# Alternating the expert down-projection output between two PSUM banks for the later routing groups

A Trainium2 kernel in raw Bass, reviewed for correctness before it was run.

## The reference

~~~python
import numpy as np
import jax
import jax.numpy as jnp
def _softmax(x, axis=-1):
    return jax.nn.softmax(x, axis=axis)
def _gelu(x):
    return jax.nn.gelu(x, approximate=True)
def _silu(x):
    return jax.nn.silu(x)
def _sigmoid(x):
    return jax.nn.sigmoid(x)
def _layernorm(x, axis=-1, eps=1e-05):
    m = jnp.mean(x, axis=axis, keepdims=True)
    v = jnp.var(x, axis=axis, keepdims=True)
    return (x - m) / jnp.sqrt(v + eps)
def _scatter_add(tgt, idx, src, axis=0):
    return tgt.at[idx].add(src)
def _segment_sum(src, seg, n):
    return jax.ops.segment_sum(src, seg, n)
kernel_name = 'mk_sandwich_d1_jaxref_r8_4c7486'
def setup_inputs(seed: int=0):
    np.random.seed(seed)
    _w = jnp.asarray
    def _L0_attn_setup():
        import jax, jax.numpy as jnp
        import numpy as np
        Bsz, L, D, N = (2, 256, 128, 16)
        LN_EPS = 1e-05
        key = jax.random.key(seed)
        ks = jax.random.split(key, 5)
        A_log = -jnp.broadcast_to(jnp.log(jnp.arange(1, N + 1, dtype=jnp.float32))[None, :], (D, N))
        return {'x': jax.random.normal(ks[0], (Bsz, L, D), jnp.float32), 'W_dt': jax.random.normal(ks[1], (D, D), jnp.float32) * 0.02, 'b_dt': jnp.zeros((D,), jnp.float32), 'W_B': jax.random.normal(ks[2], (N, D), jnp.float32) * 0.02, 'W_C': jax.random.normal(ks[3], (N, D), jnp.float32) * 0.02, 'D_param': jnp.ones((D,), jnp.float32), 'A_log': A_log, 'gamma': jnp.ones((D,), jnp.float32), 'beta': jnp.zeros((D,), jnp.float32)}
    _L0_attn_in = _L0_attn_setup()
    def _L0_ffn_setup():
        import jax, jax.numpy as jnp
        import numpy as np
        B, S, D, H, E = (2, 256, 128, 512, 8)
        TOP_K = 2
        key = jax.random.key(seed)
        ks = jax.random.split(key, 5)
        scale = 0.02
        return {'x': jax.random.normal(ks[0], (B, S, D), dtype=jnp.float32), 'gate_w': jax.random.normal(ks[1], (D, E), dtype=jnp.float32) * scale, 'gate_b': jnp.zeros((E,), dtype=jnp.float32), 'w1': jax.random.normal(ks[2], (E, D, H), dtype=jnp.float32) * scale, 'b1': jnp.zeros((E, H), dtype=jnp.float32), 'w2': jax.random.normal(ks[3], (E, H, D), dtype=jnp.float32) * scale, 'b2': jnp.zeros((E, D), dtype=jnp.float32)}
    _L0_ffn_in = _L0_ffn_setup()
    _d = {'L0_attn_x': _L0_attn_in['x'], 'L0_attn_W_dt': _L0_attn_in['W_dt'], 'L0_attn_b_dt': _L0_attn_in['b_dt'], 'L0_attn_W_B': _L0_attn_in['W_B'], 'L0_attn_W_C': _L0_attn_in['W_C'], 'L0_attn_D_param': _L0_attn_in['D_param'], 'L0_attn_A_log': _L0_attn_in['A_log'], 'L0_attn_gamma': _L0_attn_in['gamma'], 'L0_attn_beta': _L0_attn_in['beta'], 'L0_ffn_gate_w': _L0_ffn_in['gate_w'], 'L0_ffn_gate_b': _L0_ffn_in['gate_b'], 'L0_ffn_w1': _L0_ffn_in['w1'], 'L0_ffn_b1': _L0_ffn_in['b1'], 'L0_ffn_w2': _L0_ffn_in['w2'], 'L0_ffn_b2': _L0_ffn_in['b2']}
    _x0 = _d['L0_attn_x']
    _d['L0_attn_x'] = jax.random.normal(jax.random.fold_in(jax.random.key(seed), 1), (8, 512, 128), dtype=_x0.dtype)
    del _x0
    return _d
def reference(L0_attn_x, L0_attn_W_dt, L0_attn_b_dt, L0_attn_W_B, L0_attn_W_C, L0_attn_D_param, L0_attn_A_log, L0_attn_gamma, L0_attn_beta, L0_ffn_gate_w, L0_ffn_gate_b, L0_ffn_w1, L0_ffn_b1, L0_ffn_w2, L0_ffn_b2):
    def _L0_attn_ref(x, W_dt, b_dt, W_B, W_C, D_param, A_log, gamma, beta):
        import jax, jax.numpy as jnp
        import numpy as np
        Bsz, L, D, N = (2, 256, 128, 16)
        LN_EPS = 1e-05
        residual = x
        mu = jnp.mean(x, axis=-1, keepdims=True)
        var = jnp.var(x, axis=-1, keepdims=True)
        xn = (x - mu) * jax.lax.rsqrt(var + LN_EPS) * gamma + beta
        dt = jax.nn.softplus(xn @ W_dt.T + b_dt)
        A = -jnp.exp(A_log)
        B_in = xn @ W_B.T
        C_in = xn @ W_C.T
        A_bar = jnp.exp(dt[..., None] * A)
        Bx = dt[..., None] * B_in[:, :, None, :] * xn[..., None]
        def step(h, inputs):
            a_t, bx_t, c_t = inputs
            h = a_t * h + bx_t
            y_t = jnp.einsum('bn,bdn->bd', c_t, h)
            return (h, y_t)
        h0 = jnp.zeros((x.shape[0], D, N), x.dtype)
        _, ys = jax.lax.scan(step, h0, (jnp.transpose(A_bar, (1, 0, 2, 3)), jnp.transpose(Bx, (1, 0, 2, 3)), jnp.transpose(C_in, (1, 0, 2))))
        y = jnp.transpose(ys, (1, 0, 2)) + D_param * residual
        return y
    def _L0_ffn_ref(x, gate_w, gate_b, w1, b1, w2, b2):
        import jax, jax.numpy as jnp
        import numpy as np
        B, S, D, H, E = (2, 256, 128, 512, 8)
        TOP_K = 2
        gate_logits = jnp.einsum('bsd,de->bse', x, gate_w) + gate_b
        gate_weights = jax.nn.softmax(gate_logits, axis=-1)
        topk_values, topk_indices = jax.lax.top_k(gate_weights, TOP_K)
        hidden = jax.nn.relu(jnp.einsum('bsd,edh->bseh', x, w1) + b1)
        expert_out = jnp.einsum('bseh,ehd->bsed', hidden, w2) + b2
        sel = jnp.take_along_axis(expert_out, topk_indices[..., None], axis=2)
        return jnp.sum(topk_values[..., None] * sel, axis=2)
    x = L0_attn_x
    x = x + _layernorm(_L0_attn_ref(_layernorm(x, axis=-1), L0_attn_W_dt, L0_attn_b_dt, L0_attn_W_B, L0_attn_W_C, L0_attn_D_param, L0_attn_A_log, L0_attn_gamma, L0_attn_beta), axis=-1)
    x = x + _layernorm(_L0_ffn_ref(_layernorm(x, axis=-1), L0_ffn_gate_w, L0_ffn_gate_b, L0_ffn_w1, L0_ffn_b1, L0_ffn_w2, L0_ffn_b2), axis=-1)
    return x
_drawn_inputs = setup_inputs
def setup_inputs(seed=0):
    import zlib
    import numpy as np
    out = dict(_drawn_inputs(seed))
    spreads = {'L0_attn_b_dt': (0.0, 0.1),
     'L0_attn_D_param': (1.0, 0.2),
     'L0_attn_gamma': (1.0, 0.2),
     'L0_attn_beta': (0.0, 0.1),
     'L0_ffn_gate_b': (0.0, 0.1),
     'L0_ffn_b1': (0.0, 0.1),
     'L0_ffn_b2': (0.0, 0.1)}
    factors = {}
    for name, (base, spread) in spreads.items():
        noise = np.random.default_rng([zlib.crc32(name.encode()), seed]).standard_normal(out[name].shape)
        drawn = base * np.exp(spread * noise) if base else spread * noise
        out[name] = jnp.asarray(drawn.astype(out[name].dtype))
    for name, factor in factors.items():
        out[name] = (out[name] * factor).astype(out[name].dtype)
    return out
~~~

## The kernel before

This version passed the check below.

Parts that the change does not touch are left out, as marked.

~~~python
from contextlib import ExitStack
import concourse.bass as bass
from concourse import mybir
F32 = mybir.dt.float32
F32R = mybir.dt.float32r
BF16 = mybir.dt.bfloat16
I32 = mybir.dt.int32
U32 = mybir.dt.uint32
ALU = mybir.AluOpType
ACT = mybir.ActivationFunctionType
AX = mybir.AxisListType
P = 128
EPS = 1e-5
SEQS, T, D, N = 8, 512, 128, 16
E, HID, TOPK = 8, 512, 2
K = T // P
HC = HID // P
PAIRS = N // 2
CHUNK = 4
NC = N // CHUNK
GROUPS = (2, 2, 2, 2)
KM = K * max(GROUPS)
GROUP_OF = [g for g, n in enumerate(GROUPS) for _ in range(n)]
FIRST = [sum(GROUPS[:g]) for g in range(len(GROUPS))]
LAST = [sum(GROUPS[:g + 1]) - 1 for g in range(len(GROUPS))]
TILES = [n * K * TOPK + E - 1 for n in GROUPS]
TILE0 = [sum(TILES[:g]) for g in range(len(GROUPS) + 1)]
ALL_TILES = TILE0[-1]
SENT = len(GROUPS) - 1
SENT_ROWS = GROUPS[SENT] * T
NOWHERE = 1e6
TM = max(TILES)
SETS = 2
NX2 = 4
NW = 5
BATCH = 4
NB = 2
NMIX = 2
NYG = 2
NH = 3
NCH = 2
NA = 5
NU = 2
NBR = 4
NLATE = NU + 1
NHID = 2
NHT = 3
OUTS = 2
NO = 3
WCOLS = HID + HC
TOP_LINKS, SECOND_LINKS, START_LINKS, SLOT_LINKS = 8, 6, 9, 4
def cut(size):
    return [(g, TILE0[g] + j, min(size, n - j)) for g, n in enumerate(TILES) for j in range(0, n, size)]
LOADS = cut(BATCH)
STORES = cut(OUTS)
LOAD_OF = {q + j: m for m, (_, q, n) in enumerate(LOADS) for j in range(n)}
FIRST_SENT = min(m for m, (g, _, _) in enumerate(LOADS) if g == SENT)
SENT_STORES = [m for m, (g, _, _) in enumerate(STORES) if g == SENT]
STORE_OF = {q + j: m for m, (_, q, n) in enumerate(STORES) for j in range(n)}
END = SEQS * PAIRS
COST = {
    "stats": 1.3, "shift_all": 0.3, "gx": 0.72, "drive": 0.62, "scan": 1.16, "y_stats": 1.3, "x1": 2.45, "y_shift": 0.2,
    "gate_bias": 0.45, "softmax": 2.0, "second": 2.05, "starts": 2.4, "slots": 1.8, "mix": 3.6,
    "mix_shift": 0.4,
    "scales_all": 0.9, "norm": 1.6, "norm_u": 1.6, "skip_copy": 0.6, "channels": 0.7, "rows": 0.62, "spread": 0.4, "softplus": 2.7,
    "decay": 0.65, "y_scale": 0.6, "x1_scale": 1.4, "x2": 1.6, "gate_copy": 0.6, "gate_exp": 1.2, "weigh_copy": 0.5,
    "mix_scale": 0.6, "result": 1.6, "tile_copy": 0.6, "tile_relu": 1.12, "tile_keep": 0.4,
    "turn": 0.46, "turn_u": 0.46, "states": 0.9, "delta": 0.9, "reduce": 0.9, "gate_turn": 0.46, "gate_logits": 0.9,
    "count": 0.5, "weigh_turn": 0.46, "bias_mix": 0.9, "tile_turn": 0.46, "tile_pick": 0.05, "tile_up": 0.94, "tile_down": 0.94,
    "dt_add": 1.3, "norm_first": 0.9, "delta_first": 0.5, "dt_first": 0.65, "weigh": 2.4, "scatter": 1.27, "gather": 1.27, "add": 0.7,
    "weights_2": 0.4, "clear": 0.4, "rows_out": 0.4, "b_spread": 0.4, "tile_weights": 0.7, "tile_load": 0.4, "tile_store": 0.4,
# ... lines 72 to 74 left out
LANDING = 2.4
MOVES = {"weights_2": 7.2, "clear": 4.0, "rows_out": 0.15, "spread": 2.65, "b_spread": 1.4, "tile_weights": 0.85, "tile_load": 1.0,
         "store": 0.5, "scatter": 0.3, "gather": 0.3, "tile_store": 0.5, "tile_send": 0.3, "yg_load": 1.0}
HOP = 0.18
URGENCY = {
    "weights_2": 19.5, "clear": 5, "stats": 25, "scales_all": 4, "shift_all": 13, "norm": 25.5, "norm_first": 11.5,
    "turn": 21.5, "channels": 12, "states": 10, "rows": 12, "rows_out": 0, "delta": 5.5, "delta_first": 21.5,
    "softplus": 3, "gx": 7.5, "norm_u": 16.5, "turn_u": 25, "skip_copy": 22.5, "spread": 14.5, "b_spread": 9.5,
    "drive": 23.5, "decay": 5.5, "scan": 20.5, "weigh": 16, "reduce": 26.5, "y_stats": 13, "y_scale": 18, "x1": 5.5,
    "x1_scale": 25, "y_shift": 6.5, "x2": 13.5, "gate_turn": 22, "gate_copy": 1, "gate_logits": 3.5, "gate_bias": 14,
    "gate_exp": 13.5, "softmax": 8, "second": 20.5, "count": 9, "starts": 14.5, "slots": 6.5, "scatter": 15.5,
    "id_shift": 14.5, "id_set": 28, "tile_ids": 7, "tile_load": 27, "tile_turn": 26.5, "tile_copy": 28,
    "tile_weights": 12.5, "tile_pick": 7, "tile_up": 45.5, "tile_relu": 36, "tile_down": 12, "tile_keep": 4,
    "tile_send": 0, "tile_store": 12.5, "weigh_turn": 33, "weigh_copy": 22.5, "yg_load": 29.5, "gather": 22.5,
    "bias_mix": 23.5, "mix": 25, "mix_scale": 20.5, "mix_shift": 7, "result": 26, "add": 0, "store": 2.5, "dt_add": 7.5,
    "dt_first": 5,
}
WARM, WARM_UP, HEAD_WARM, TURN_WARM = 0.26, 16.0, 14, 2
BUSY_UNTIL = {"DVE": 6.1, "ACT": 6.4, "PE": 7.0, "POOL": 2.7, "SP": 8.5}
PAIR_READS = ("gx", "softmax", "second", "starts", "slots", "y_shift")
POOL_READS = ("weigh", "dt_add")
ROW_DMA, ROW_GAP = ("scatter", "gather", "tile_send"), 1.3
ON = {
    "DVE": "norm_first dt_first stats shift_all gx drive scan y_stats x1 gate_bias softmax second starts slots y_shift mix mix_shift add tile_ids id_shift",
    "ACT": "id_set scales_all norm norm_u skip_copy channels rows softplus decay y_scale x1_scale x2 gate_copy gate_exp weigh_copy "
           "mix_scale result tile_copy tile_relu tile_keep",
    "PE": "turn turn_u states delta delta_first reduce gate_turn gate_logits count weigh_turn bias_mix tile_turn tile_pick tile_up tile_down",
    "POOL": "dt_add weigh scatter gather tile_send",
    "SP": "weights_2 clear rows_out b_spread spread tile_weights tile_load tile_store yg_load store",
}
ENGINE = {kind: engine for engine, kinds in ON.items() for kind in kinds.split()}
def tasks(alone):
    todo = {}
    def at(kind, i, part, *after):
        todo[kind, i, part] = (URGENCY[kind], [a for a in after if a in todo or a[1] >= 0])
    def scan_of(n):
        return ("scan", n, 1)
    def dt_of(b):
        return ("dt_add" if b else "dt_first", b, 0)
    def before(n, h, far):
        return (2 * n + h - far) // 2, (2 * n + h - far) % 2
    at("weights_2", 0, 0, scan_of(2 * PAIRS), *(("clear", i, 0) for i in range(SETS)))
    for i in range(SETS):
        at("clear", i, 0, scan_of(4 + 4 * i))
    for b in range(1, SEQS):
        at("stats", b, 0)
    at("scales_all", 0, 0, *(("stats", b, 0) for b in range(1, SEQS)))
    at("shift_all", 0, 0, ("scales_all", 0, 0))
    for b in range(SEQS):
        n0 = PAIRS * b
        due = scan_of(n0 - PAIRS)
        if b:
            at("norm", b, 0, ("shift_all", 0, 0), due)
        else:
            at("norm_first", 0, 0)
        at("turn", b, 0, ("norm" if b else "norm_first", b, 0))
        at("channels", b, 0, ("turn", b, 0), ("gx", b - 2, 0))
        at("states", b, 0, ("channels", b, 0))
        at("rows", b, 0, ("states", b, 0), ("rows_out", b - 2, 0))
        at("rows_out", b, 0, ("rows", b, 0), ("b_spread", n0 - PAIRS - 1, 0), ("spread", b - 2, NC - 1))
        if b:
            at("delta", b, 0, ("rows", b, 0))
        else:
            at("delta_first", 0, 0, ("states", 0, 0))
        at("softplus", b, 0, ("delta" if b else "delta_first", b, 0), *([dt_of(b - 1)] if b else []))
        at(*dt_of(b), ("softplus", b, 0), ("decay", n0 - PAIRS - 1, 1))
        at("gx", b, 0, dt_of(b), ("drive", n0 - 1, 1))
# ... lines 142 to 163 left out
        at("gate_exp", b, 0, ("gate_bias", b, 0))
    at("y_shift", 0, 0, ("x1", SEQS - 1, 0))
    for g in range(len(GROUPS)):
        at("softmax", g, 0, *(("gate_exp", b, 0) for b in range(FIRST[g], LAST[g] + 1)))
# ... lines 168 to 171 left out
        for b in range(FIRST[g], LAST[g] + 1):
            for r in range(TOPK * K):
                at("scatter", b, r, ("slots", g, 0), ("clear", g % SETS, 0),
                   *([("id_shift" if r >= K else "id_set", b, 0)] if g == SENT else []),
                   *(("tile_load", m, 0) for m, (gg, _, _) in enumerate(LOADS) if gg == g - SETS))
            if g == SENT:
                at("id_set", b, 0, *(("scatter", b - NX2, r) for r in range(TOPK * K)))
                at("id_shift", b, 0, *(("scatter", b, r) for r in range(K)))
        for m, (gg, q, n) in enumerate(LOADS):
            if gg == g:
                if g == SENT:
                    at("tile_ids", m, 0, ("tile_load", m, 0))
                at("tile_load", m, 0, ("tile_turn", m - NB, 0), *([("tile_ids", m - NB, 0)] if LOADS[m - NB][0] == SENT else []),
                   *(("scatter", b, r) for b in range(FIRST[g], LAST[g] + 1) for r in range(TOPK * K)))
                at("tile_turn", m, 0, ("tile_load", m, 0), ("tile_copy", m - 1, 0))
                at("tile_copy", m, 0, ("tile_turn", m, 0),
                   *([("tile_up", LOADS[m - NB][1] + LOADS[m - NB][2] - 1, 0)] if m >= NB else []))
        for q in range(TILE0[g], TILE0[g + 1]):
            at("tile_weights", q, 0, ("slots", g, 0), ("tile_relu", q - NW, 0))
            at("tile_pick", q, 0, ("slots", g, 0), ("tile_turn", LOAD_OF[q], 0), ("tile_up", q - 1, 0))
            at("tile_up", q, 0, ("tile_copy", LOAD_OF[q], 0), ("tile_weights", q, 0), ("tile_up", q - 1, 0),
               *((("tile_relu", q - NLATE - NHID, 0), scan_of(END - 1)) if q >= alone else (("tile_relu", q - NHID, 0),)))
            at("tile_relu", q, 0, ("tile_up", q, 0), ("tile_down", q - NHT, 0))
            m = STORE_OF[q]
            at("tile_down", q, 0, ("tile_relu", q, 0), ("tile_pick", q, 0), ("tile_keep", m - 1, 0), ("weights_2", 0, 0),
               ("tile_down", q - 1, 0))
            if q == STORES[m][1] + STORES[m][2] - 1:
                kept = [("tile_send", STORES[m - NO][1] + j, 0) for j in range(STORES[m - NO][2])] if m - NO in SENT_STORES else [
                    ("tile_store", m - NO, 0)]
                at("tile_keep", m, 0, ("tile_down", q, 0), *kept)
                if g == SENT:
                    for j in range(STORES[m][2]):
                        at("tile_send", STORES[m][1] + j, 0, ("tile_keep", m, 0), ("tile_ids", LOAD_OF[STORES[m][1] + j], 0))
                else:
                    at("tile_store", m, 0, ("tile_keep", m, 0))
        for b in range(FIRST[g], LAST[g] + 1):
            at("weigh_turn", b, 0, ("slots", g, 0), ("bias_mix", b - 2, 0))
            at("weigh_copy", b, 0, ("weigh_turn", b, 0))
            if g == SENT:
                at("yg_load", b, 0, ("weigh", END - 1, 0), *(("tile_send", q, 0) for q in range(TILE0[g], TILE0[g + 1])))
            for r in range(TOPK * K if g != SENT else 0):
                at("gather", b, r, *([("weigh", END - 1, 0)] if b >= NYG else []),
                   *(("tile_store", m, 0) for m, (gg, _, _) in enumerate(STORES) if gg == g))
            at("bias_mix", b, 0, ("weigh_copy", b, 0), ("store", b - NMIX, 0), ("slots", len(GROUPS) - 1, 0),
               *([("yg_load", b, 0)] if g == SENT else (("gather", b, r) for r in range(TOPK * K))))
            at("mix", b, 0, ("bias_mix", b, 0), ("slots", len(GROUPS) - 1, 0))
            at("mix_scale", b, 0, ("mix", b, 0))
            at("mix_shift", b, 0, ("mix_scale", b, 0), ("y_shift", 0, 0))
            at("result", b, 0, ("mix_shift", b, 0))
            at("add", b, 0, ("result", b, 0))
            at("store", b, 0, ("add", b, 0))
    return todo
MISC_USE = {"turn": "channels", "states": "rows", "delta": "softplus", "turn_u": "skip_copy", "gate_turn": "gate_copy",
            "gate_logits": "gate_bias", "count": "starts", "weigh_turn": "weigh_copy", "bias_mix": "mix", "tile_turn": "tile_copy"}
# ... lines 226 to 340 left out
def program(nc, x, w_dt_t, w_bc_t, b_dt, d_param, a_log, gamma, beta, gate_w, gate_b, w1_rows, w2, b2, out):
    slots_in = [nc.dram_tensor(f"slots_in{i}", [TM * P, D + 1], F32, kind="Internal").ap() for i in range(SETS)]
    slots_out = [nc.dram_tensor(f"slots_out{g}", [n * P, D], F32, kind="Internal").ap() for g, n in enumerate(TILES) if g != SENT]
    yg_dram = nc.dram_tensor("yg_dram", [TOPK * SENT_ROWS + TILES[SENT] * P, D], F32, kind="Internal").ap()
    rows_dram = [nc.dram_tensor(f"rows_dram{i}", [2 * N, T], F32, kind="Internal").ap() for i in range(2)]
    x_in = x.rearrange("b (k p) d -> b p k d", p=P)
    x_out = out.rearrange("b (k p) d -> b p k d", p=P)
    with ExitStack() as ctx:
        def sb(name, shape, dt=F32):
            return ctx.enter_context(nc.sbuf_tensor(name, shape, dt))
        def bank(name, n=1):
            return ctx.enter_context(nc.psum_tensor(name, [P, 512 * n], F32))
# ... lines 353 to 460 left out
        names = """pool_set dve_set small small_w small_a w2_in decay_exp decay_set zero_set stats moments logs scales
# ... lines 462 to 466 left out
            mix_scale shift_half mix_shift result_ready out_ready tile_turned tile_ready tile_hid hid_t_ready
            tile_out tile_copied clear_set y_shifted id_ready id_shifted dst_ready""".split()
        s = {n: ctx.enter_context(nc.semaphore(n)) for n in names}
        x_loaded = [ctx.enter_context(nc.semaphore(f"x_loaded{i}")) for i in range(SEQS)]
        rows_stored = [ctx.enter_context(nc.semaphore(f"rows_stored{i}")) for i in range(2)]
        b_loaded = [ctx.enter_context(nc.semaphore(f"b_loaded{i}")) for i in range(NBR)]
        c_loaded = [ctx.enter_context(nc.semaphore(f"c_loaded{i}")) for i in range(NC)]
        scattered = [ctx.enter_context(nc.semaphore(f"scattered{i}")) for i in range(NX2)]
        gathered = [ctx.enter_context(nc.semaphore(f"gathered{i}")) for i in range(SEQS)]
        w_loaded = [ctx.enter_context(nc.semaphore(f"w_loaded{i}")) for i in range(NW)]
        tile_loaded = [ctx.enter_context(nc.semaphore(f"tile_loaded{i}")) for i in range(NB)]
        sent = [ctx.enter_context(nc.semaphore(f"sent{i}")) for i in range(NO)]
        stored = [ctx.enter_context(nc.semaphore(f"stored{i}")) for i in range(NO)]
        written = [ctx.enter_context(nc.semaphore(f"written{i}")) for i in range(NMIX)]
        zeroed = [ctx.enter_context(nc.semaphore(f"zeroed{i}")) for i in range(SETS)]
        steps, alone = order()
        pace = paced(steps)
        pairs = pairs_ended(steps)
        def after(eng, sem, n):
            if n > 0:
                eng.wait_ge(sem, n)
        def chain(eng, sem, per, index):
            n = [0]
            def link(ins):
                n[0] += 1
                ins.then_inc(sem, 1)
                eng.wait_ge(sem, per * index + n[0])
            return link
        def hidden(q):
            if q < alone:
                return hid_ps[q % NHID]
            free = u_ps + [gx_ps] + [hid_ps[(alone + i) % NHID] for i in range(NHID)]
            return free[(q - alone) % len(free)]
        def walk(parts):
            for _, kind, i, part in steps:
                if kind in parts:
                    parts[kind](i, part)
        def yg(b):
            if b < NYG:
                return yg_first[:, b]
            i = b - NYG
            return c_rep[:].rearrange("p q n t -> p (q n t)")[:, i * TOPK * T:(i + 1) * TOPK * T].rearrange("p (r d) -> p r d", d=D)
        def blank():
            return w2_f[:, 0:TM * (D + 1)]
        def x2_sent(eng, b):
            after(eng, scattered[b % NX2], 16 * TOPK * K * (b // NX2 + 1))
        def tiles_sent(o, last):
            return sum(STORES[m][2] for m in SENT_STORES if m % NO == o and m <= last)
        def out_free(eng, m):
            if m in SENT_STORES:
                eng.wait_ge(sent[m % NO], 16 * tiles_sent(m % NO, m))
            else:
                eng.wait_ge(stored[m % NO], 16 * (m // NO + 1))
        def loads_done(eng, g):
            last = max(m for m, (gg, _, _) in enumerate(LOADS) if gg == g)
            for i in range(NB):
                eng.wait_ge(tile_loaded[i], 16 * ((last - i) // NB + 1))
        def group_stored(eng, g):
            last = max(m for m, (gg, _, _) in enumerate(STORES) if gg == g)
            for o in range(NO):
                after(eng, stored[o], 16 * ((last - o) // NO + 1))
        block = ctx.enter_context(nc.Block())
        @block.sync
        def _(sp):
            def weights_2(_, __):
                for i in range(SETS):
                    sp.wait_ge(zeroed[i], 16)
# ... lines 534 to 580 left out
            def tile_store(m, _):
                g, q, n = STORES[m]
                sp.wait_ge(s["tile_copied"], m + 1)
                j = q - TILE0[g]
                sp.dma_start(slots_out[g][j * P:(j + n) * P, :].rearrange("(j p) d -> p j d", p=P),
                             ot[:, m % NO, 0:n * D].rearrange("p (j d) -> p j d", d=D)).then_inc(stored[m % NO], 16)
            def yg_load(b, _):
                for o in range(NO):
                    sp.wait_ge(sent[o], 16 * tiles_sent(o, len(STORES)))
                sp.wait_ge(s["weighed"], END)
                for c in range(TOPK):
# ... lines 592 to 594 left out
            def store(b, _):
                sp.wait_ge(s["out_ready"], b + 1)
                sp.dma_start(x_out[b], mix[:, b % NMIX]).then_inc(written[b % NMIX], 16)
            sp.dma_start(x1[:, 0:K], x_in[0]).then_inc(x_loaded[0], 16)
            for dst, src in ((w_bc[:], w_bc_t), (w_dt[:], w_dt_t)):
                sp.dma_start(dst, src).then_inc(s["small_w"], 16)
            for b in range(1, SEQS):
                sp.dma_start(x1[:, K * b:K * (b + 1)], x_in[b]).then_inc(x_loaded[b], 16)
            for dst, src in ((gate[:], gate_w), (b2_f[:], b2), (gate_bias[:], gate_b[None, :].to_broadcast([P, E]))):
                sp.dma_start(dst, src).then_inc(s["small"], 16)
            walk(dict(weights_2=weights_2, clear=clear, rows_out=rows_out, b_spread=b_spread, spread=spread, tile_weights=tile_weights,
                      tile_load=tile_load, tile_store=tile_store, yg_load=yg_load, store=store))
            for i in range(NMIX):
                sp.wait_ge(written[i], 16 * (SEQS // NMIX))
        @block.gpsimd
        def _(pool):
# ... lines 611 to 643 left out
            def scatter(b, r):
# ... lines 645 to 650 left out
                if g == SENT and r % K == 0:
                    pool.wait_ge(s["id_shifted"] if r else s["id_ready"], b - FIRST[g] + 1)
                tiles_out(b, r, "scatter")
                nc.gpsimd.indirect_dma_start(
# ... lines 655 to 667 left out
            def tile_send(q, _):
                m = STORE_OF[q]
                pool.wait_ge(s["tile_copied"], m + 1)
                pool.wait_ge(s["dst_ready"], LOAD_OF[q] - FIRST_SENT + 1)
                j, i = q - STORES[m][1], q - TILE0[SENT]
                nc.gpsimd.indirect_dma_start(
                    out=yg_dram, out_offset=bass.IndirectOffsetOnAxis(dst[:, i:i + 1], 0),
                    in_=ot[:, m % NO, j * D:(j + 1) * D], in_offset=None).then_inc(sent[m % NO], 16)
            nc.gpsimd.memset(ident[:], 0.0)
            nc.gpsimd.memset(before[:], 1.0)
# ... lines 678 to 691 left out
        def _(act):
# ... lines 693 to 727 left out
            def rows_copy(b, _):
                act.wait_ge(s["rows_ps"], b + 1)
                after(act, rows_stored[b % 2], 16 * (b // 2))
                nc.scalar.activation(rows[:, b % 2], misc[0:2 * N, :], ACT.Copy).then_inc(s["rows_ready"], 1)
            def softplus(b, _):
                act.wait_ge(s["z_ps"], b + 1)
# ... lines 734 to 754 left out
            def x1_scale(b, _):
                act.wait_ge(s["x1_mom"], b + 1)
                nc.scalar.activation(lv_1[:], mv_1[:, :, 1], ACT.Ln, bias=eps[:, 0:1])
                nc.scalar.activation(nm_1[:], mv_1[:, :, 0], ACT.Copy, scale=-1.0).then_inc(s["x1_log"], 1)
                act.wait_ge(s["x1_log"], b + 1)
                nc.scalar.activation(rs_1[:], lv_1[:], ACT.Exp, scale=-0.5).then_inc(s["x1_scale"], 1)
# ... lines 761 to 772 left out
            def id_set(b, _):
# ... lines 774 to 776 left out
                nc.scalar.activation(x2[:, b % NX2, :, D], id_i[:, K * (b - FIRST[SENT]):K * (b - FIRST[SENT] + 1)],
                                     ACT.Copy).then_inc(s["id_ready"], 1)
            def gate_copy(b, _):
                act.wait_ge(s["x2_turned"], b + 1)
                after(act, s["logits_ps"], b)
                nc.scalar.activation(x2_t[:], misc[:], ACT.Copy).then_inc(s["x2_copied"], 1)
            def gate_exp(b, _):
                act.wait_ge(s["route_max"], b + 1)
                nc.scalar.activation(r_neg[:], r_max[:], ACT.Copy, scale=-1.0).then_inc(s["route_neg"], 1)
                act.wait_ge(s["route_neg"], b + 1)
                at = K * (b - FIRST[GROUP_OF[b]])
# ... lines 788 to 790 left out
            def weigh_copy(b, _):
                act.wait_ge(s["g_turned"], b + 1)
                after(act, s["bias_ps"], b - 1)
                nc.scalar.activation(gt[:, b % 2], misc[0:E, :], ACT.Copy).then_inc(s["g_copied"], 1)
            def tile_copy(m, _):
                g, q, n = LOADS[m]
                act.wait_ge(s["tile_turned"], m + 1)
                if m >= NB:
                    act.wait_ge(s["tile_hid"], LOADS[m - NB][1] + LOADS[m - NB][2])
                nc.scalar.activation(xt_t[:, m % NB, 0:n * P], misc[:, 0:n * P], ACT.Copy).then_inc(s["tile_ready"], 1)
            def tile_relu(q, _):
                act.wait_ge(s["tile_hid"], q + 1)
                after(act, s["tile_out"], q - NHT + 1)
                for c in range(HC):
                    last = nc.scalar.activation(hid_t[:, q % NHT, c * P:(c + 1) * P], hidden(q)[:, c * P:(c + 1) * P],
                                                ACT.Relu, bias=w_tile[:, q % NW, HID + c:HID + c + 1])
                last.then_inc(s["hid_t_ready"], 1)
            def tile_keep(m, _):
                g, q, n = STORES[m]
                act.wait_ge(s["tile_out"], q + n)
                if m >= NO:
                    out_free(act, m - NO)
                nc.scalar.activation(ot[:, m % NO, 0:n * D], out_ps[:, 0:n * D], ACT.Copy).then_inc(s["tile_copied"], 1)
            def mix_scale(b, _):
                act.wait_ge(s["mix_mom"], b + 1)
                rsqrt(mv_m[:, :, 1], lv_m[:], rs_m[:], s["mix_log"], s["mix_scale"], b + 1)
            def result(b, _):
                act.wait_ge(s["mix_shift"], b + 1)
                for k in range(K):
                    last = nc.scalar.activation(mix[:, b % NMIX, k], mix[:, b % NMIX, k], ACT.Identity, bias=nb_f[:, k:k + 1],
                                                scale=rs_m[:, k:k + 1])
                last.then_inc(s["result_ready"], 1)
            act.preload_act_table_set("natural_log_exp_and_others")
            for dst, src in ((gam[:], gamma[:, None]), (bet[:], beta[:, None]), (decay[:], a_log), (bdt[:], b_dt[:, None]),
                             (skip[:], d_param[:, None])):
                act.dma_start(dst, src).then_inc(s["small_a"], 16)
            act.wait_ge(s["dve_set"], 1)
            scales(0, 1, 1)
            act.wait_ge(s["small_a"], 16 * 5)
            nc.scalar.activation(decay[:], decay[:], ACT.Exp).then_inc(s["decay_exp"], 1)
            walk(dict(scales_all=lambda _, __: scales(1, SEQS, 2), norm=norm, norm_u=norm_u, skip_copy=skip_copy, channels=channels, rows=rows_copy,
                      softplus=softplus, decay=decay_, y_scale=y_scale, x1_scale=x1_scale, x2=x2_norm,
                      gate_copy=gate_copy, id_set=id_set, gate_exp=gate_exp, weigh_copy=weigh_copy, tile_copy=tile_copy,
                      tile_relu=tile_relu, tile_keep=tile_keep, mix_scale=mix_scale, result=result))
        @block.vector
        def _(dve):
# ... lines 837 to 844 left out
            def stats(b, _):
                dve.wait_ge(x_loaded[b], 16)
                moments(lambda k: x1[:, K * b + k, :], st[:, b], mv[:, b], s["stats"], s["moments"], b + 1)
            def shift_x(lo, hi, n):
                dve.wait_ge(s["scales"], n)
# ... lines 850 to 880 left out
            def x1_sum(b, _):
                dve.wait_ge(s["y_scale"], b + 1)
                for k in range(K):
                    last = nc.vector.scalar_tensor_tensor(out=x1[:, K * b + k], in0=y_ps[:, k * P:(k + 1) * P], scalar=rs_y[:, b, k:k + 1],
                                                          in1=x1[:, K * b + k], op0=ALU.mult, op1=ALU.add)
                last.then_inc(s["x1_ready"], 1)
                dve.wait_ge(s["x1_ready"], b + 1)
                moments(lambda k: x1[:, K * b + k, :], st_1, mv_1, s["x1_stats"], s["x1_mom"], b + 1)
            def gate_bias_(b, _):
# ... lines 890 to 945 left out
            def slots(g, _):
# ... lines 947 to 959 left out
                nc.vector.tensor_scalar(expert[:, TILE0[g]:TILE0[g + 1]], exp_f[:, 0:nt], float(E - 1), None,
                                        ALU.min).then_inc(s["routed"], 1)
            def mix_sum(b, _):
                dve.wait_ge(gathered[b], 16 * (TOPK if GROUP_OF[b] == SENT else TOPK * K))
                dve.wait_ge(s["bias_ps"], b + 1)
                after(dve, written[b % NMIX], 16 * (b // NMIX))
# ... lines 966 to 998 left out
            def tile_ids(m, _):
                g, q, n = LOADS[m]
                dve.wait_ge(tile_loaded[m % NB], 16 * (m // NB + 1))
                i = q - TILE0[g]
                nc.vector.tensor_tensor(dst[:, i:i + n], xt[:, m % NB, 0:n, D], spare[:, i:i + n], ALU.min).then_inc(s["dst_ready"], 1)
            nc.vector.memset(eps[:, 0:1], EPS)
            nc.vector.memset(eps[:, 1:2], EPS * EPS)
# ... lines 1006 to 1030 left out
        def _(pe):
# ... lines 1032 to 1035 left out
            def misc_free(kind, n):
                if written_for:
                    last, count = written_for[-1]
                    for sem in misc_readers[last]:
                        pe.wait_ge(s[sem], count)
                written_for.append((kind, n))
            def turn_x(b, _):
                pe.wait_ge(s["normed"], b + 1)
                misc_free("turn", b + 1)
                for k in range(K):
# ... lines 1046 to 1048 left out
            def turn_u(b, _):
                pe.wait_ge(s["normed_u"], b + 1)
                misc_free("turn_u", b + 1)
                for k in range(K):
# ... lines 1053 to 1055 left out
            def states(b, _):
                pe.wait_ge(s["xa_ready"], b + 1)
                misc_free("states", b + 1)
                nc.tensor.matmul(misc[0:2 * N, :], w_bc[:], xa[:, b % 2], start=True, stop=True).then_inc(s["rows_ps"], 1)
            def delta(b, _):
                if b:
                    misc_free("delta", b + 1)
                z = misc if b else hid_ps[0]
                nc.tensor.matmul(z[:], w_dt[:], xa[:, b % 2], start=True, stop=True).then_inc(s["z_ps"], 1)
            def reduce(n, _):
                b, r = n // PAIRS, n % PAIRS
                if r == 0:
                    after(pe, s["x1_ready"], b)
                    nc.tensor.matmul(y_ps[:], none[0:1], none[0:1, 0:1].to_broadcast([1, T]), start=True, stop=False)
                    pe.wait_ge(s["skip_ready"], b + 1)
                    for k in range(K):
                        nc.tensor.matmul(y_ps[:, k * P:(k + 1) * P], u_t[:, b % 2, k * P:(k + 1) * P], ident[:], start=False,
                                         stop=False, is_transpose=True)
                pe.wait_ge(s["weighed"], n + 1)
                for h in range(2):
                    for k in range(K):
# ... lines 1077 to 1079 left out
            def gate_turn(b, _):
                pe.wait_ge(s["x2_ready"], b + 1)
                misc_free("gate_turn", b + 1)
                for k in range(K):
# ... lines 1084 to 1086 left out
            def gate_logits(b, _):
                misc_free("gate_logits", b + 1)
                if b == 0:
                    pe.wait_ge(s["small"], 16 * 3)
                pe.wait_ge(s["x2_copied"], b + 1)
                for k in range(K):
                    last = nc.tensor.matmul(misc[:, k * E:(k + 1) * E], x2_t[:, k * P:(k + 1) * P], gate[:], start=True,
                                            stop=True)
                last.then_inc(s["logits_ps"], 1)
            def count(g, _):
                kk = K * GROUPS[g]
                pe.wait_ge(s["mask_ready"], g + 1)
                misc_free("count", g + 1)
                m = mask[:, 0:kk].rearrange("p k e -> p (k e)")
                nc.tensor.matmul(misc[:, 0:kk * E], before[:], m, start=True, stop=True)
                nc.tensor.matmul(misc[:, kk * E:2 * kk * E], ones[:], m, start=True, stop=True).then_inc(s["prefix_ready"], 1)
            def weigh_turn(b, _):
                g = GROUP_OF[b]
                pe.wait_ge(s["chosen_ready"], g + 1)
                misc_free("weigh_turn", b + 1)
                for k in range(K):
# ... lines 1108 to 1110 left out
            def bias_mix(b, _):
                pe.wait_ge(s["g_copied"], b + 1)
                misc_free("bias_mix", b + 1)
                for k in range(K):
                    last = nc.tensor.matmul(misc[:, k * P:(k + 1) * P], gt[:, b % 2, k * P:(k + 1) * P], b2_f[:], start=True, stop=True)
                last.then_inc(s["bias_ps"], 1)
            def tile_turn(m, _):
                g, q, n = LOADS[m]
                pe.wait_ge(tile_loaded[m % NB], 16 * (m // NB + 1))
                misc_free("tile_turn", m + 1)
                for j in range(n):
                    last = nc.tensor.matmul(misc[:, j * P:(j + 1) * P], xt[:, m % NB, j, 0:D], ident[:], start=True, stop=True,
                                            is_transpose=True)
                last.then_inc(s["tile_turned"], 1)
            def warm(_, y_open):
                nc.tensor.matmul(y_ps[:] if y_open else out_ps[:], none[:], none[:, 0:1].to_broadcast([P, T]),
                                 start=not y_open, stop=not y_open)
            picked = {}
            def tile_pick(q, _):
                g = max(g for g in range(len(GROUPS)) if TILE0[g] <= q)
                if q == TILE0[g]:
                    pe.wait_ge(s["routed"], g + 1)
                    pe.wait_ge(s["w2_in"], 16)
                picked[q] = pe.value_load(expert[0:1, q:q + 1], min_val=0, max_val=E - 1)
            def tile_up(q, _):
                m = LOAD_OF[q]
                j = q - LOADS[m][1]
                if j == 0:
                    pe.wait_ge(s["tile_ready"], m + 1)
                pe.wait_ge(w_loaded[q % NW], 16 * (q // NW + 1))
                if q >= alone:
                    pe.wait_ge(s["scanned"], 2 * END)
                after(pe, s["hid_t_ready"], q - (NLATE + NHID if q >= alone else NHID) + 1)
                for c in range(HC):
                    last = nc.tensor.matmul(hidden(q)[:, c * P:(c + 1) * P], w_tile[:, q % NW, c * P:(c + 1) * P],
                                            xt_t[:, m % NB, j * P:(j + 1) * P], start=True, stop=True)
                last.then_inc(s["tile_hid"], 1)
            def tile_down(q, _):
                m = STORE_OF[q]
                j = q - STORES[m][1]
                pe.wait_ge(s["hid_t_ready"], q + 1)
                if j == 0:
                    after(pe, s["tile_copied"], m)
                e = picked.pop(q)
                for c in range(HC):
                    last = nc.tensor.matmul(out_ps[:, j * D:(j + 1) * D], hid_t[:, q % NHT, c * P:(c + 1) * P],
                                            w2_f[:, bass.ds(e * HC * D + c * D, D)], start=(c == 0), stop=(c == HC - 1))
                last.then_inc(s["tile_out"], 1)
            pe.wait_ge(s["zero_set"], 1)
            for i in range(HEAD_WARM):
                warm(i, 0)
            pe.wait_ge(s["pool_set"], 2)
            turn_x(0, 0)
            for i in range(TURN_WARM):
                warm(i, 0)
            pe.wait_ge(s["small_w"], 16 * 2)
            walk(dict(turn=lambda b, r: turn_x(b, r) if b else None, delta_first=delta, turn_u=turn_u, states=states, delta=delta, reduce=reduce,
                      gate_turn=gate_turn, gate_logits=gate_logits, count=count, weigh_turn=weigh_turn, bias_mix=bias_mix,
                      warm=warm, tile_turn=tile_turn, tile_pick=tile_pick, tile_up=tile_up, tile_down=tile_down))
def kernel(**inputs):
    import numpy as np
    import concourse.bacc as bacc
    from concourse.bass_utils import run_bass_kernel_spmd
    a = {k: np.asarray(v) for k, v in inputs.items()}
    arrays = {
        "x": a["L0_attn_x"],
        "w_dt_t": a["L0_attn_W_dt"].T,
# ... lines 1178 to 1191 left out
    args = [nc.dram_tensor(k, v.shape, mybir.dt.from_np(v.dtype), kind="ExternalInput").ap() for k, v in arrays.items()]
    out = nc.dram_tensor("out", (SEQS, T, D), F32, kind="ExternalOutput").ap()
# ... lines 1194 to 1197 left out
~~~

## The change

The down-projection of every expert tile accumulates in `out_ps`, so each batch waits until ScalarE has copied the previous batch out. Once the last sequence has been added into `x1`, the scan accumulator `y_ps` has no further use. From group `TWO_BANKS` on, store batches therefore alternate between `y_ps` and `out_ps`. A batch then waits only for the copy two batches back, plus the last `x1` step. The task graph gets the same relaxed dependency, so the computed instruction order can overlap `tile_down` with `tile_keep`.

~~~diff
--- before.py
+++ after.py
@@ -30,8 +30,9 @@
 SENT_ROWS = GROUPS[SENT] * T
 NOWHERE = 1e6
 TM = max(TILES)
 SETS = 2
+TWO_BANKS = 2
 NX2 = 4
 NW = 5
 BATCH = 4
 NB = 2
@@ -102,8 +103,11 @@
     "POOL": "dt_add weigh scatter gather tile_send",
     "SP": "weights_2 clear rows_out b_spread spread tile_weights tile_load tile_store yg_load store",
 }
 ENGINE = {kind: engine for engine, kinds in ON.items() for kind in kinds.split()}
+def two_banks(m):
+    return STORES[m][0] >= TWO_BANKS
+FIRST_LATE = min(m for m in range(len(STORES)) if two_banks(m))
 def tasks(alone):
     todo = {}
     def at(kind, i, part, *after):
         todo[kind, i, part] = (URGENCY[kind], [a for a in after if a in todo or a[1] >= 0])
@@ -192,9 +196,9 @@
             at("tile_up", q, 0, ("tile_copy", LOAD_OF[q], 0), ("tile_weights", q, 0), ("tile_up", q - 1, 0),
                *((("tile_relu", q - NLATE - NHID, 0), scan_of(END - 1)) if q >= alone else (("tile_relu", q - NHID, 0),)))
             at("tile_relu", q, 0, ("tile_up", q, 0), ("tile_down", q - NHT, 0))
             m = STORE_OF[q]
-            at("tile_down", q, 0, ("tile_relu", q, 0), ("tile_pick", q, 0), ("tile_keep", m - 1, 0), ("weights_2", 0, 0),
+            at("tile_down", q, 0, ("tile_relu", q, 0), ("tile_pick", q, 0), *([("tile_keep", m - 2, 0), ("x1", SEQS - 1, 0)] if two_banks(m) else [("tile_keep", m - 1, 0)]), ("weights_2", 0, 0),
                ("tile_down", q - 1, 0))
             if q == STORES[m][1] + STORES[m][2] - 1:
                 kept = [("tile_send", STORES[m - NO][1] + j, 0) for j in range(STORES[m - NO][2])] if m - NO in SENT_STORES else [
                     ("tile_store", m - NO, 0)]
@@ -496,8 +500,10 @@
             if q < alone:
                 return hid_ps[q % NHID]
             free = u_ps + [gx_ps] + [hid_ps[(alone + i) % NHID] for i in range(NHID)]
             return free[(q - alone) % len(free)]
+        def out_bank(m):
+            return y_ps if two_banks(m) and m % 2 == FIRST_LATE % 2 else out_ps
         def walk(parts):
             for _, kind, i, part in steps:
                 if kind in parts:
                     parts[kind](i, part)
@@ -809,9 +815,9 @@
                 g, q, n = STORES[m]
                 act.wait_ge(s["tile_out"], q + n)
                 if m >= NO:
                     out_free(act, m - NO)
-                nc.scalar.activation(ot[:, m % NO, 0:n * D], out_ps[:, 0:n * D], ACT.Copy).then_inc(s["tile_copied"], 1)
+                nc.scalar.activation(ot[:, m % NO, 0:n * D], out_bank(m)[:, 0:n * D], ACT.Copy).then_inc(s["tile_copied"], 1)
             def mix_scale(b, _):
                 act.wait_ge(s["mix_mom"], b + 1)
                 rsqrt(mv_m[:, :, 1], lv_m[:], rs_m[:], s["mix_log"], s["mix_scale"], b + 1)
             def result(b, _):
@@ -1149,12 +1155,14 @@
                 m = STORE_OF[q]
                 j = q - STORES[m][1]
                 pe.wait_ge(s["hid_t_ready"], q + 1)
                 if j == 0:
-                    after(pe, s["tile_copied"], m)
+                    after(pe, s["tile_copied"], m - 1 if two_banks(m) else m)
+                    if two_banks(m):
+                        pe.wait_ge(s["x1_ready"], SEQS)
                 e = picked.pop(q)
                 for c in range(HC):
-                    last = nc.tensor.matmul(out_ps[:, j * D:(j + 1) * D], hid_t[:, q % NHT, c * P:(c + 1) * P],
+                    last = nc.tensor.matmul(out_bank(m)[:, j * D:(j + 1) * D], hid_t[:, q % NHT, c * P:(c + 1) * P],
                                             w2_f[:, bass.ds(e * HC * D + c * D, D)], start=(c == 0), stop=(c == HC - 1))
                 last.then_inc(s["tile_out"], 1)
             pe.wait_ge(s["zero_set"], 1)
             for i in range(HEAD_WARM):
~~~

## The check

The check is the build for the chip, then a run in the instruction-level simulator with its race detector on. The run must end, and the outputs must be finite and agree with the reference within bounds. The ways it can end:

A. it passes
B. a data race: two accesses to the same memory (SBUF, PSUM or DRAM) that nothing orders, a PSUM bank conflict among them
C. a semaphore race: a wait that different increments can meet, or an increment or clear that is not ordered with a wait and can change what the wait sees
D. deadlock or hang: instructions wait on each other for ever, whether the build finds the cycle, the simulator stops, or the run times out
E. NaN or inf turns up in an output or on the way
F. wrong values: finite, but they differ from the reference by more than the check allows
G. a read of memory that was never written or still holds another tile's data, or an access out of bounds
H. the build refuses the kernel: no space, an operand or instruction that the hardware rules do not allow, or a check of the builder such as low-precision accumulation
I. the chip stops the program with an error

## The review, before the run

**Which batch uses which bank.** Each group has 2·4·2+7 = 23 tiles, hence 12 store batches (eleven of two, one of one). Groups start at m = 0, 12, 24 and 36, so `FIRST_LATE` is 24. From there even m use `y_ps` and odd m use `out_ps`. `tile_down` and `tile_keep` both call `out_bank(m)`, so writer and reader agree.

**Handing `y_ps` over.** The last readers are the statistics and `x1_sum` of sequence 7, on DVE. `x1_ready` rises once per sequence, on the last instruction that reads `y_ps`; the following `moments` reads `x1`. `pe.wait_ge(s["x1_ready"], SEQS)` waits for 8, so it covers all of them. All reduces precede that in the dependency chain. Safe.

**Reusing each bank.**
- m=24 waits for `tile_copied` 23. Batch 23 may still be read from `out_ps`, while PE writes `y_ps`.
- m=25 waits for 24, so keep 23 has left `out_ps`.
- m=26 waits for 25, so keep 24 has left `y_ps`.
- m=36, across the group boundary, waits for 35, so keep 34 is done.

The Trainium skill's PSUM page forbids two engines on one bank and quadrant at once. These waits keep PE and ACT on different banks.

**Accumulation flags.** `start=(c == 0)` restarts each tile over whatever the scan left. The start for j=1 clears only status bits, after tile j=0 has finished. `out_ps` already used this pattern. Reads cover exactly the `n * D` columns written, including the one-tile batches 35 and 47.

**Warm matmuls.** `warm` writes `y_ps` only while a sum is open, otherwise `out_ps`, and carries no wait. The old version passed the race detector with unguarded `out_ps` writes, so those should precede the tile phase. No sum is open after sequence 7. The placement code is not shown.

**Graph against waits.** `("tile_keep", m - 2, 0)` and `("x1", SEQS - 1, 0)` match the two PE waits. No wait refers to a step later in the global order.

**Blocking before `x1` of sequence 7.** Tile 46 is the first of group 2.
- With its `tile_down` held, relu 46 to 48 and up 46 to 50 can still run.
- Relu 49 needs down 46, because `NHT` is 3.
- `tile_copy` of load 15 needs up 53, so `tile_turn` of load 15 can hold `misc` until about the last scan.
- That is a cycle only if sequence 7 still needs `misc` for `turn`, `states`, `delta` or `turn_u`.

Group 2 must first pass gating, `slots` and 16 scatters at 1.27 µs beside `weigh`. That puts load 15 well into sequence 7's scans, after those steps. From the last scan to `x1`, only `weigh`, reduce, statistics, scale and add remain, none using `misc`.

**Late hidden banks.** An earlier `alone` is still covered. `hidden(q)` rotates through five banks, and the wait on relu q−5 matches. Tile alone+3 takes the bank of alone−2, whose relu it awaits.

**Order of the keeps: least trust.** `tile_copied` is a count, yet keep m+1 no longer depends on keep m through `tile_down`. If the scheduler put keep m+1 first, `tile_store` m would read `ot` too early.
- `tile_down` stays ordered through `("tile_down", q - 1, 0)`.
- The release of `ot` slots follows the earlier keeps in order.
- So keep m becomes ready no later than keep m+1. Both have urgency 4, and keep m is inserted first.

The order then rests on the placement code, which is not shown. Other counted steps such as `tile_ids` and `weigh_turn` rely on that code already.

**Rest.** The `ot` ring of three keeps its `out_free` waits. `stored`, `sent`, `tile_out` and `hid_t_ready` counts are untouched. Both banks are fp32 and wide enough. The arithmetic is unchanged.

Chances: A 0.75, B 0.08, C 0.02, D 0.08, E 0.01, F 0.03, G 0.01, H 0.01, I 0.01.

Forecast: A

## The result

The version passed the check.

## An earlier try

An earlier version of this change failed with a data race:

~~~text
PsumBankConflict: PSUM bank conflict (core 0): PE WRITE(out_ps) and the earlier Activation READ(out_ps) both use PSUM bank 5, partitions 0-31, and nothing orders them: the earlier instruction is Activation instruction #640 and engine PE is only synchronized with Activation instructions through #639. Two engines may not access one 2048-byte PSUM bank within the same 32-partition quadrant at the same time, reads included and whether or not their bytes overlap (here partitions 0-127 on Activation and 0-127 on PE): the bank is one single-ported RAM per partition and the hardware does not arbitrate. On trn2 the NEFF runs to completion and NRT reports TRAINIUM_NC_ERROR_TYPE_PSUM_COLLISION (NRT_EXEC_COMPLETED_WITH_ERR, code 1004), a colliding read can return corrupted data and a colliding Activation or DVE write is mostly dropped; measured for every pairing of a PE write, an Activation read or write and a DVE read or write in one block, clean across quadrants and across banks. Order the two with a semaphore wait, or put them on different banks. (neuron-cc's scheduler fences such pairs, in a pass concourse does not run; Tile serializes the accesses to each PSUM bank.)
[cut]
~~~

From that version to this one:

~~~diff
--- before.py
+++ after.py
@@ -100,18 +100,19 @@
     "ACT": "id_set scales_all norm norm_u skip_copy channels rows softplus decay y_scale x1_scale x2 gate_copy gate_exp weigh_copy "
            "mix_scale result tile_copy tile_relu tile_keep",
     "PE": "turn turn_u states delta delta_first reduce gate_turn gate_logits count weigh_turn bias_mix tile_turn tile_pick tile_up tile_down",
     "POOL": "dt_add weigh scatter gather tile_send",
     "SP": "weights_2 clear rows_out b_spread spread tile_weights tile_load tile_store yg_load store",
 }
 ENGINE = {kind: engine for engine, kinds in ON.items() for kind in kinds.split()}
 def two_banks(m):
     return STORES[m][0] >= TWO_BANKS
+FIRST_LATE = min(m for m in range(len(STORES)) if two_banks(m))
 def tasks(alone):
     todo = {}
     def at(kind, i, part, *after):
         todo[kind, i, part] = (URGENCY[kind], [a for a in after if a in todo or a[1] >= 0])
     def scan_of(n):
         return ("scan", n, 1)
     def dt_of(b):
         return ("dt_add" if b else "dt_first", b, 0)
     def before(n, h, far):
@@ -495,19 +496,19 @@
                 ins.then_inc(sem, 1)
                 eng.wait_ge(sem, per * index + n[0])
             return link
         def hidden(q):
             if q < alone:
                 return hid_ps[q % NHID]
             free = u_ps + [gx_ps] + [hid_ps[(alone + i) % NHID] for i in range(NHID)]
             return free[(q - alone) % len(free)]
         def out_bank(m):
-            return y_ps if two_banks(m) and m % 2 else out_ps
+            return y_ps if two_banks(m) and m % 2 == FIRST_LATE % 2 else out_ps
         def walk(parts):
             for _, kind, i, part in steps:
                 if kind in parts:
                     parts[kind](i, part)
         def yg(b):
             if b < NYG:
                 return yg_first[:, b]
             i = b - NYG
             return c_rep[:].rearrange("p q n t -> p (q n t)")[:, i * TOPK * T:(i + 1) * TOPK * T].rearrange("p (r d) -> p r d", d=D)
~~~

## Which parts matter

Each of these was run through the same check:

- the change without its part at lines 813 to 813 (from `nc.scalar.activation(ot[:, m % NO, 0:n * D], out_ps[:, 0:n * D], ACT.C`) of the kernel before: failed with a data race ("PsumBankConflict: PSUM bank conflict (core 0): PE WRITE(out_ps) and the earlier Activation READ(out_ps) both use PSUM bank 5, partitions 0-31, and nothing orders them: the earlier instruction is Activation instruction #649 and engine PE is only synchronized with Activation instructions through #648. Two engines may not access one 2048-byte PSUM bank within the same 32-partition quadrant at the same time, reads included and whether or not their bytes overlap (here partitions 0-127 on Activation and 0-127 on PE): the bank is one single-ported RAM per parti")
- the change without its part at lines 1153 to 1156 (from `after(pe, s["tile_copied"], m)`) of the kernel before: gave wrong values ("output 0 (8, 512, 128): relative error 3.932e-01 (under 2e-2 is asked for); farthest at (4, 340, 5): -5.066126346588135 for 0.9882379770278931")

## Why

**The first late batch is the riskiest trip.** Each group has 2·4·2+7 = 23 tiles, cut into 12 store batches. Group 2 therefore opens at m = 24, so `FIRST_LATE` is 24.
- Batch 23 is not late and uses `out_ps`.
- For m = 24, `after(pe, s["tile_copied"], m - 1 if two_banks(m) else m)` waits for 23. That covers keeps 0 to 22 and not keep 23.
- `m % 2 == FIRST_LATE % 2` sends batch 24 to `y_ps`, so keep 23 may still be reading `out_ps`.

The earlier try had `two_banks(m) and m % 2`, which put batch 24 in `out_ps`. Its report shows PE writing `out_ps` while an earlier Activation read of it is unordered by exactly one instruction. By count, only m = 24 breaks: the last user of its bank was m−1, while the wait covers m−2. Between that try and this version only `FIRST_LATE` and the parity test changed, so they decide it.

**Later batches.** For m = 25 the last user of `out_ps` is batch 23, and the wait for 24 covers it. From m = 26 on, the last user of the bank is always m−2, and the wait for m−1 copies covers it. This includes m = 36, where a group begins, because parity runs on m and does not restart per group.

**Writer and reader must name the same bank.** Both now call `out_bank(m)`.
- With the reader left on `out_ps`, the run failed with a PE write against an Activation read. This fits keep 24 reading `out_ps` while batch 25 writes it after waiting for only 24 copies.
- With the `tile_down` part left out, the output was wrong by 3.932e-01. The writer stayed on `out_ps` under the old wait, while the keeps of even late batches read `y_ps`, which still held scan results. The farthest element is in sequence 4, the first sequence of group 2.

**Taking over `y_ps`.** `x1_sum` reads `y_ps`, and `last.then_inc(s["x1_ready"], 1)` fires once per sequence. `pe.wait_ge(s["x1_ready"], SEQS)` therefore asks for all eight. It keeps PE off the bank while VectorE reads it, and keeps the tile sums away from an open scan sum. Without both it and its graph edge, `start=(c == 0)` could clear the written-bits of a live accumulation and overwrite its columns. With the edge kept, the computed order should still place the late tiles after the last `reduce` on PE, and the wait is then what keeps PE from overwriting `y_ps` under VectorE's reads. Dropping that line alone was not run. `hidden(q)` hands out `u_ps`, `gx_ps` and `hid_ps` only, so the late hidden tiles do not claim `y_ps`; `warm` writes it only with `y_open` set.

**Graph and waits must agree.** PE executes in the order that `order()` computes. Without `("x1", SEQS - 1, 0)` in the graph, a late `tile_down` could be placed ahead of the last `reduce`. PE would then wait for `x1_ready` at 8, which needs that later `reduce`. This was not run.

**Not settled.** The runs do not separate the `x1_ready` wait from the bank choice in the writer, and the graph edit was not run alone. The placement of `warm`, which writes `out_ps` without a wait, and the order of consecutive keeps, which `tile_copied` counts, come from code left out above. The pass covers them for the order computed here and proves no general rule.

## On a chip

No run on a chip is shown, and neither is any timing, so the overlap this change aims for is unmeasured. The bank hand-offs quoted above rest on semaphore waits in the code and do not depend on engine speeds. The Trainium skill's PSUM page says that a collision on the chip ends with an error status and can corrupt the data read, so a missing wait would matter there too.

## The review in hindsight

The forecast was right. The step that decided it was "m=24 waits for `tile_copied` 23. Batch 23 may still be read from `out_ps`, while PE writes `y_ps`." The review got there by counting the group starts and working out the parity of the first late batch. By the count above, the earlier try failed on that very trip, with the banks swapped. It also checked that "writer and reader agree", an agreement that both runs with a part left out show to be needed.

It placed the least trust in the order of the keeps, which was fair, since that order rests on code left out above. The runs show the start of the alternation and the agreement of the two `out_bank` calls to be fragile, and they say nothing against the keeps. Its line "No wait refers to a step later in the global order" was stated flatly although `order()` is left out above. The matching graph edges support it, and the pass bears it out.

## What to carry to other kernels

When a buffer goes from one bank to two and the wait is loosened from the previous copy to the one before it, work out the first trip under the new rule separately. Its predecessor still used the old bank, so either the new bank comes first or that trip keeps the old wait. Check that writer and reader select the bank by the same expression, because a mismatch on either side failed above, once as a race and once as wrong values. For a bank taken over from another phase, find the semaphore that its last reader raises and compare the awaited count with the trips of that phase.
